# A change to a kernel

A Trainium2 kernel in raw Bass. Each change is traced through the code before it is run; then its result is given, and at the end why.

## The inputs

The reference program's inputs, by name, type and shape:

~~~text
x: float32 [4, 512, 128]
ctx_768: float32 [4, 77, 96]
mask_BxS2_bk0: bool [4, 77]
mask_BxS2_bf1: bool [4, 77]
L0_attn_A_log: float32 [64]
L0_attn_WB: float32 [64, 128]
L0_attn_WC: float32 [128, 64]
L0_attn_D: float32 [128]
L0_attn_Wg: float32 [64, 128]
L0_attn_bg: float32 [64]
L0_attn_Wout: float32 [128, 128]
L0_attn_bout: float32 [128]
L0_attn_gamma: float32 [128]
L0_attn_beta: float32 [128]
L0_xattn_Wq: float32 [128, 128]
L0_xattn_Wk: float32 [96, 128]
L0_xattn_Wv: float32 [96, 128]
L0_xattn_Wo: float32 [128, 128]
L0_ffn_k0: bool [256, 512]
L0_ffn_k1: bool [512, 512]
L0_ffn_k2: bool [512, 128]
L0_ffn_s0: float32 []
L0_ffn_s1: float32 []
L0_ffn_s2: float32 []
L1_attn_Wk: float32 [128, 128]
L1_attn_bk: float32 [128]
L1_attn_Wv: float32 [128, 128]
L1_attn_bv: float32 [128]
L1_attn_ln_g: float32 [128]
L1_attn_ln_b: float32 [128]
L1_attn_Wo: float32 [128, 128]
L1_attn_bo: float32 [128]
L1_xattn_Wq: float32 [128, 1024]
L1_xattn_Wk: float32 [96, 1024]
L1_xattn_Wv: float32 [96, 1024]
L1_xattn_Wo: float32 [1024, 128]
L1_xattn_bo: float32 [128]
L1_ffn_w_router: float32 [128, 8]
L1_ffn_wi: float32 [8, 128, 512]
L1_ffn_wo: float32 [8, 512, 128]
L2_attn_ln1_w: float32 [128]
L2_attn_ln1_b: float32 [128]
L2_attn_q_w: float32 [128, 128]
L2_attn_q_b: float32 [128]
L2_attn_k_w: float32 [128, 128]
L2_attn_k_b: float32 [128]
L2_attn_v_w: float32 [128, 128]
L2_attn_v_b: float32 [128]
L2_attn_o_w: float32 [128, 128]
L2_attn_o_b: float32 [128]
L2_attn_ln2_w: float32 [128]
L2_attn_ln2_b: float32 [128]
L2_attn_fc_w: float32 [512, 128]
L2_attn_fc_b: float32 [512]
L2_attn_proj_w: float32 [128, 512]
L2_attn_proj_b: float32 [128]
L2_xattn_ln_x_g: float32 [96]
L2_xattn_ln_x_b: float32 [96]
L2_xattn_ln_l_g: float32 [128]
L2_xattn_ln_l_b: float32 [128]
L2_xattn_qn_g: float32 [64]
L2_xattn_kn_g: float32 [64]
L2_xattn_Wq: float32 [128, 128]
L2_xattn_Wkv: float32 [256, 96]
L2_xattn_Wlkv: float32 [256, 128]
L2_xattn_Wo: float32 [128, 128]
L2_xattn_bo: float32 [128]
L2_ffn_W1: float32 [8, 128, 512]
L2_ffn_b1: float32 [8, 512]
L2_ffn_W2: float32 [8, 512, 128]
L2_ffn_b2: float32 [8, 128]
L2_ffn_Wr: float32 [128, 8]
L2_ffn_br: float32 [8]
L3_attn_w_qkv: float32 [384, 128]
L3_attn_w_r1: float32 [128, 128]
L3_attn_b_r1: float32 [128]
L3_attn_w_r2: float32 [1, 128]
L3_attn_b_r2: float32 [1]
L3_attn_w_out: float32 [128, 128]
L3_attn_b_out: float32 [128]
L3_xattn_Wq: float32 [128, 128]
L3_xattn_Wk: float32 [96, 128]
L3_xattn_Wv: float32 [96, 128]
L3_xattn_Wo: float32 [128, 128]
L3_ffn_w_gate: float32 [512, 128]
L3_ffn_w_up: float32 [512, 128]
L3_ffn_w_down: float32 [128, 512]
~~~

## The kernel

This version passes the check below. Parts that the changes do not touch are left out, as marked.

~~~python
from contextlib import ExitStack
import concourse.bass as bass
from concourse import mybir
F32 = mybir.dt.float32
BF16 = mybir.dt.bfloat16
U8 = mybir.dt.uint8
ALU = mybir.AluOpType
ACT = mybir.ActivationFunctionType
AX = mybir.AxisListType
B, T, D = 4, 512, 128
LANES = (0, 1)
P = 128
NT = T // P
CTX, CD = 77, 96
H = 16
DH = D // H
DW = 64
EPS = 1e-5
E = 8
FF = 512
FC = FF // P
CAP = 80
# ... lines 23 to 39 left out
VECTORS = [("bg", 1), ("A_log", 1), ("D", 1), ("gamma", 1), ("beta", 1), ("bout", 1),
# ... lines 41 to 43 left out
           ("qn_g", 1), ("kn_g", 1), ("xbo2", 1), ("b1", E * FC), ("b2", E),
# ... lines 45 to 51 stand in the diff
KEEP_ROW = 6 * DH
def places(columns):
    at, out = 0, {}
# ... lines 55 to 67 left out
    def link(self, ins):
        self.wait(self.mark(ins))
def rep(ap, axis, n):
    ap = ap.unsqueeze(axis)
    shape = list(ap.shape)
    shape[axis] = n
    return ap.broadcast_to(shape)
class Net:
    def __init__(self, nc, stack, dram):
        self.nc, self.stack, self.dram = nc, stack, dram
        self.w, self.loaded, self.group = {}, {}, {}
        self.layer_no = 0
        for group, columns in WEIGHTS.items():
# ... lines 81 to 90 left out
        self.ps = [stack.enter_context(nc.psum_tensor(f"psum_lane{j}", [P, 4, 512], F32)) for j in LANES]
# ... lines 92 to 96 left out
        self.half = self.sb("minus_half", [P, 4 * NT])
        self.one16 = self.sb("ones_bf16", [1, P], BF16)
        self.ident16 = self.sb("ident_bf16", [P, P], BF16)
# ... lines 100 to 118 left out
        self.group[group] = tile
        for name, (a, b) in where.items():
            self.w[name] = tile[:, a:b]
    def signals(self, names):
        names = names.split()
        assert len(names) <= len(self.pool) and len(set(names)) == len(names)
        return dict(zip(names, self.pool))
    def have(self, eng, *groups):
        for group in groups:
# ... lines 128 to 132 left out
    def tmp(self, name, shape, dtype=F32):
        return self.layer.enter_context(self.nc.sbuf_tensor(f"{name}_{self.layer_no}", shape, dtype))
# ... lines 135 to 138 left out
def vector_layernorm(k, dve, c, S, src, out, st, done, n_rows=P, tiles=NT, lanes=LANES, base=0):
# ... lines 140 to 159 left out
def pool_layernorm(k, pool, S, st, n_rows=P, tiles=NT, lanes=LANES, base=0):
# ... lines 161 to 166 left out
    def __init__(self, k, S, st, base=0, via=None, ready=None, bias=None, bank=3, yT=None,
                 bank_x=2, x_factor=1.0, y_scale=None, y_at=("tail_y", 1, 0), tile_scale=None, ready_from=0):
        self.k, self.S, self.st, self.base, self.via = k, S, st, base, via
        self.ready, self.bias, self.bank, self.yT = ready, bias, bank, yT
# ... lines 171 to 177 left out
        k, S = self.k, self.S
# ... lines 179 to 187 left out
        k, S = self.k, self.S
# ... lines 189 to 202 left out
        k, S = self.k, self.S
# ... lines 204 to 226 left out
        k, S = self.k, self.S
# ... lines 228 to 249 left out
        pool_layernorm(self.k, pool, self.S, self.st, base=self.base)
def setup(k):
    nc = k.nc
    S = k.signals("filled c16_in")
# ... lines 254 to 259 left out
        def _(sp):
            for group in ("const", "vec"):
                sp.dma_start(k.group[group][:, :], k.dram[group]).then_inc(k.loaded[group], 16)
            sp.dma_start(wide16[:, :], k.dram["const16"]).then_inc(S["c16_in"], 16)
            sp.dma_start(raw0[:, :, :], k.dram["k0"].rearrange("(a p) n -> p a n", p=P)).then_inc(k.signs_loaded, 16)
            sp.dma_start(raw1[:, :, :], k.dram["k1"].rearrange("(a p) n -> p a n", p=P)).then_inc(k.signs_loaded, 16)
            sp.dma_start(raw2[:, :, :], k.dram["k2"].rearrange("(a p) n -> p a n", p=P)).then_inc(k.signs_loaded, 16)
            for group in ("L0", "WC", "ctxw", "L1", "rows", "L1wi", "L1wo", "L2", "L2w1", "L2w2", "L3"):
                sp.dma_start(k.group[group][:, :], k.dram[group]).then_inc(k.loaded[group], 16)
        @block.gpsimd
        def _(pool):
            c = Chain(pool, S["filled"])
            c.mark(pool.memset(k.half[:, :], -0.5))
            c.mark(pool.memset(k.one16[:, :], 1.0))
            c.mark(pool.memset(k.first_pair[:, :], 1.0))
            c.mark(pool.memset(k.keep8[:, :], 0.0))
            pool.wait_ge(k.signs_loaded, 48)
            for f in range(FC):
                c.mark(pool.tensor_scalar(k.signs1[:, f, :], raw1[:, f, :], 2.0, -1.0, ALU.mult, ALU.add))
            c.wait(c.n)
        @block.vector
        def _(dve):
            k.have(dve, "const", "vec")
            dve.tensor_copy(k.ident16[:, :], k.w["ident"])
            dve.tensor_copy(k.tri16[:, :], k.w["tri"])
            dve.tensor_copy(k.ones16[:, :], k.w["ones"])
            dve.wait_ge(S["c16_in"], 16)
            dve.tensor_copy(k.c16[:, :], wide16[:, :])
            dve.wait_ge(k.signs_loaded, 48)
            dve.tensor_tensor(k.signs0[:, :], raw0[:, 0, :], raw0[:, 1, :], ALU.subtract)
            dve.tensor_scalar(k.signs2[:, :, :], raw2[:, :, :], 2.0, -1.0, ALU.mult, ALU.add)
# ... lines 291 to 293 left out
    S = k.signals("x_in xT")
# ... lines 295 to 297 left out
        def _(sp):
            for j in LANES:
                b = 2 * g + j
                one = bass.ds(b, 1)
                sp.dma_start(k.X[j][:, :, :], x[one, :, :].rearrange("a (t p) n -> p (a t) n", p=P)).then_inc(S["x_in"], 16)
            for j in LANES:
                one = bass.ds(2 * g + j, 1)
                sp.dma_start(k.ctxT[j][:, :], ctxT[one, :, :].rearrange("a p n -> p (a n)")).then_inc(S["x_in"], 16)
                sp.dma_start(k.ctx[j][:, :], ctx[one, :, :].rearrange("a p n -> p (a n)")).then_inc(S["x_in"], 16)
                for m in (0, 1):
                    sp.dma_start(k.maskrow[m][j][:, :], k.dram[f"mask{m}"][one, :]).then_inc(S["x_in"], 16)
            sp.wait_ge(S["x_in"], 16 * 10)
        @block.tensor
        def _(pe):
            k.have(pe, "const")
            pe.wait_ge(S["x_in"], 16 * 10)
            for j in LANES:
                for t in range(NT):
                    ins = pe.transpose(k.ps[j][:, 2, t * P:(t + 1) * P], k.X[j][:, t, :], k.w["ident"])
                ins.then_inc(S["xT"], 1)
        @block.scalar
        def _(act):
            for j in LANES:
                act.wait_ge(S["xT"], j + 1)
                act.activation(k.XT[j][:, :], k.ps[j][:, 2, :], ACT.Copy)
# ... lines 323 to 325 left out
    S = k.signals("stored cleared")
    with nc.Block(no_gpsimd_drain=True) as block:
        @block.sync
        def _(sp):
            for j in LANES:
                out = k.dram["out"][bass.ds(2 * g + j, 1), :, :].rearrange("a (t p) n -> p (a t) n", p=P)
                sp.dma_start(out, k.X[j][:, :, :]).then_inc(S["stored"], 16)
            sp.wait_ge(S["stored"], 32)
        @block.gpsimd
        def _(pool):
            pool.memset(k.first_pair[:, :], 0.0).then_inc(S["cleared"], 1)
            pool.wait_ge(S["cleared"], 1)
# ... lines 338 to 340 left out
    S = k.signals("pre gate scanned hT_ps hT h_tok hn hnT_ps hnT y step act_step"
                  + LN_SIGNALS + TAIL_SIGNALS)
# ... lines 343 to 424 left out
            def _(pool):
                pool_layernorm(k, pool, S, st)
                tail.gpsimd(pool)
        k.close()
def cross_attention(k, wq, wk, wv, wo, group, wide, bias=None, mask=None):
    nc, w = k.nc, k.w
    HG = 4
    GROUPS = H // HG
    UNITS = 2 * NT * GROUPS
    dh = DW if wide else DH
    inner = H * dh
    KC = inner // P
    VW = dh + 1
    SC = HG * CTX
    scale = float(dh) ** -0.5
    S = k.signals("zeros kT_ps kT kblock v_ps v vones qT_ps qT mask scores less exp pT_ps pT pv attn aT_ps aT y "
                  "step" + LN_SIGNALS + TAIL_SIGNALS)
    with k.scratch():
        st = [k.tmp(f"stats{j}", [P, NT, 10]) for j in LANES]
        kT = [k.tmp(f"kT{j}", [P, H if wide else KC, CTX]) for j in LANES]
        V = [k.tmp(f"V{j}", [CTX, H, VW]) for j in LANES]
        qT = [k.tmp(f"qT{j}", [P, KC, T]) for j in LANES]
        prob = [k.tmp(f"prob{j}", [P, 2, SC]) for j in LANES]
        pT = [k.tmp(f"pT{j}", [CTX, HG * P]) for j in LANES]
        nmax = [k.tmp(f"nmax{j}", [P, 2, HG]) for j in LANES]
        rsum = [k.tmp(f"rsum{j}", [P, H]) for j in LANES]
        attn = [k.tmp(f"attn{j}", [P, (1 if wide else NT), inner]) for j in LANES]
# ... lines 452 to 459 left out
        TURN, WEIGH, DIVIDE = 3, 4, 5
# ... lines 461 to 463 left out
        def unit(n):
            j, u = n % 2, n // 2
            return j, u, u // GROUPS, u % GROUPS
# ... lines 467 to 514 left out
                def transposes(n):
                    j, u, t, hg = unit(n)
                    pe.wait_ge(S["exp"], n + 1)
                    if n >= 2:
                        pe.wait_ge(S["pT"], n - 1)
                    for h in range(HG):
                        ins = pe.transpose(k.ps[j][0:CTX, 2, h * P:(h + 1) * P],
                                           prob[j][:, u % 2, h * CTX:(h + 1) * CTX], w["ident"])
                    ins.then_inc(S["pT_ps"], 1)
# ... lines 524 to 670 left out
            def _(pool):
                if wide:
                    for j in LANES:
                        pool.memset(kT[j][:, :, :], 0.0).then_inc(S["zeros"], 1)
                for j in LANES:
                    pool.memset(V[j][:, :, dh:VW], 1.0).then_inc(S["vones"], 1)
                tail.gpsimd(pool)
# ... lines 678 to 680 left out
    S = k.signals("signs signs1 scales h1_ps h1 h2_ps h2 yT_ps y_done step" + LN_SIGNALS + TAIL_SIGNALS)
# ... lines 682 to 685 left out
        h1 = [k.tmp(f"h1{j}", [P, FC, T]) for j in LANES]
# ... lines 687 to 691 left out
            def _(pool):
                for c in (2, 3):
                    pool.tensor_copy(w1[:, c, :], k.signs1[:, c, :]).then_inc(S["signs1"], 1)
                tail.gpsimd(pool)
# ... lines 696 to 740 left out
            def _(dve):
                k.have(dve, "vec")
                c = Chain(dve, S["step"])
                dve.tensor_scalar(sc[:, 0:1], w["s0"], 4.0, None, ALU.mult)
                dve.tensor_scalar(sc[:, 1:2], w["s1"], 2.0, None, ALU.mult).then_inc(S["scales"], 1)
                dve.tensor_copy(w0[:, :], k.signs0[:, :]).then_inc(S["signs"], 1)
                dve.tensor_copy(w1[:, 0:2, :], k.signs1[:, 0:2, :])
                dve.tensor_copy(w2[:, :, :], k.signs2[:, :, :]).then_inc(S["signs"], 1)
                tail.vector(dve, c)
# ... lines 750 to 764 left out
    for step in range(3):
# ... lines 766 to 774 left out
def l1_quaternion(k):
    nc, w = k.nc, k.w
    NQ = NT * D // 4
    S = k.signals("kv_ps square norm2 root bound memory n n_ps nT y step" + LN_SIGNALS + TAIL_SIGNALS)
# ... lines 779 to 782 left out
        sq = [k.tmp(f"sq{j}", [P, NQ, 4]) for j in LANES]
        n2 = [k.tmp(f"n2{j}", [P, NQ]) for j in LANES]
        root = [k.tmp(f"root{j}", [P, NQ]) for j in LANES]
        inv = [k.tmp(f"inv{j}", [P, NQ]) for j in LANES]
        prod = [k.tmp(f"prod{j}", [P, 4, NQ, 4]) for j in LANES]
        bound = [k.tmp(f"bound{j}", [P, NQ, 4]) for j in LANES]
        nT = [k.tmp(f"nT{j}", [P, T]) for j in LANES]
# ... lines 790 to 822 left out
            def _(act):
                k.have(act, "vec")
                for j in LANES:
                    act.wait_ge(S["norm2"], j + 1)
                    act.activation(root[j][:, :], n2[j][:, :], ACT.Sqrt).then_inc(S["root"], 1)
                for j in LANES:
                    act.wait_ge(S["n_ps"], j + 1)
                    act.activation(nT[j][:, :], k.ps[j][:, 0, :], ACT.Identity, bias=w["ln_b"],
                                   scale=w["ln_g"]).then_inc(S["nT"], 1)
                tail.scalar(act)
# ... lines 833 to 891 left out
            def _(pool):
                pool_layernorm(k, pool, S, st)
                tail.gpsimd(pool)
# ... lines 895 to 901 left out
def l1_mixture(k):
    nc, w = k.nc, k.w
    NB = 2 * NT
    SL = E * CAP
    S = k.signals("logits less exp masks cum disp taken xin h_ps h eo_ps eo gates gd ct_ps ct y_tile step"
                  + LN_SIGNALS + TAIL_SIGNALS)
# ... lines 908 to 912 left out
        mask = k.tmp("mask", [P, 2, NB, E]); mask16 = k.tmp("mask16", [P, 2, NB, E], BF16)
        gate = k.tmp("gate", [P, NB, E])
        total = k.tmp("total", [P, E, 2 * NB]); upto = k.tmp("upto", [P, E, 2 * NB])
# ... lines 916 to 919 left out
        hid = k.tmp("hid", [P, E, FC * CAP])
        eo = k.tmp("eo", [CAP, E, D])
        ct = k.tmp("ct", [CAP, 2, E * P])
        tail = Tail(k, S, st, y_at=("y_tile", NT, 0))
# ... lines 924 to 983 left out
                    ins.then_inc(S["y_tile"], 1)
# ... lines 985 to 999 left out
                        act.wait_ge(S["y_tile"], i - 1)
# ... lines 1001 to 1032 left out
                c.link(dve.tensor_tensor_scan(upto[:, :, :].rearrange("p e b -> p (e b)"), w["restart"],
                                              total[:, :, :].rearrange("p e b -> p (e b)"), 0.0, ALU.mult, ALU.add))
# ... lines 1035 to 1054 left out
            def _(pool):
                k.have(pool, "const")
                pool.wait_ge(S["gates"], 1)
                for i in range(NB):
                    for e in range(E):
                        ins = pool.tensor_scalar(gd[:, i, e * CAP:(e + 1) * CAP], w["slot"], pos[:, i, e:e + 1],
                                                 gate[:, i, e:e + 1], ALU.is_equal, ALU.mult)
                    ins.then_inc(S["gd"], 1)
                tail.gpsimd(pool)
        k.close()
def l2_linear_attention(k):
    nc, w = k.nc, k.w
    VW = DH + 1
    S = k.signals("n1 n1_ps n1T qkv_ps z expz qk vones kv_in kv_prod attn a_ps aT o_ps oT o_tok x1 n2 n2_ps n2T fc_ps h "
                  "y step" + LN_SIGNALS + TAIL_SIGNALS)
    with k.scratch():
        st = [k.tmp(f"stats{j}", [P, NT, 10]) for j in LANES]
        xn = [k.tmp(f"xn{j}", [P, NT, D]) for j in LANES]
# ... lines 1073 to 1080 left out
        rs = [k.tmp(f"rs{j}", [P, H]) for j in LANES]
        attn = [k.tmp(f"attn{j}", [P, NT, D]) for j in LANES]
# ... lines 1083 to 1227 left out
def l2_perceiver(k):
# ... lines 1229 to 1235 stand in the diff
        cn = [k.tmp(f"cn{j}", [CTX, CD]) for j in LANES]
        cnT = [k.tmp(f"cnT{j}", [CD, CTX]) for j in LANES]
        xn = [k.tmp(f"xn{j}", [P, NT, D]) for j in LANES]
        xnT = [k.tmp(f"xnT{j}", [P, T]) for j in LANES]
        ckv = [k.tmp(f"ckv{j}", [CTX, 2 * D]) for j in LANES]
        qk = [k.tmp(f"qk{j}", [P, NT, 2 * D]) for j in LANES]
        V = [k.tmp(f"V{j}", [P, NT, D]) for j in LANES]
        sq = [k.tmp(f"sq{j}", [P, NT, 2 * D]) for j in LANES]
        csq = [k.tmp(f"csq{j}", [CTX, D]) for j in LANES]
# ... lines 1245 to 1251 stand in the diff
        nmax = [k.tmp(f"nmax{j}", [P, 2]) for j in LANES]
        rs = [k.tmp(f"rs{j}", [P, 2]) for j in LANES]
# ... lines 1254 to 1259 stand in the diff
        with nc.Block(no_gpsimd_drain=True) as block:
            @block.tensor
            def _(pe):
# ... lines 1263 to 1282 left out
                for j in LANES:
# ... lines 1284 to 1289 left out
                    pe.transpose(k.ps[j][:, 2, 0:CTX], ckv[j][:, 0:D], w["ident"][0:CTX, 0:CTX]).then_inc(S["q_ps"], 1)
                pe.wait_ge(S["q_sb"], 2)
                pe.wait_ge(S["mask"], 2)
                def scores(n):
# ... lines 1294 to 1303 stand in the diff
                    j, u, t, h = unit(n)
                    pe.wait_ge(S["exp"], n + 1)
                    if n >= 2:
                        pe.wait_ge(S["pT"], n - 1)
                        pe.wait_ge(S["attn"], n - 1)
                    for b in range(NT):
                        pe.transpose(k.ps[j][:, 2, b * P:(b + 1) * P], prob[j][:, u % 2, b * P:(b + 1) * P], w["ident"])
                    pe.transpose(k.ps[j][0:CTX, 3, 0:P], prob[j][:, u % 2, T:KEYS], w["ident"]).then_inc(S["pT_ps"], 1)
                def values(n):
                    j, u, t, h = unit(n)
                    pe.wait_ge(S["pT"], n + 1)
                    pe.wait_ge(S["pTc"], n + 1)
                    out = k.ps[j][:, 3, 2 * P:2 * P + DW]
                    for b in range(NT):
                        pe.matmul(out, pT[j][:, b * P:(b + 1) * P], V[j][:, b, h * DW:(h + 1) * DW],
# ... lines 1319 to 1331 stand in the diff
                        ins = pe.transpose(k.ps[j][:, 2, t * P:(t + 1) * P], xn[j][:, t, :], w["ident"])
# ... lines 1333 to 1338 left out
            def _(act):
                k.have(act, "vec")
                for j in LANES:
                    act.wait_ge(S["cn_ps"], j + 1)
                    act.activation(cnT[j][:, :], k.ps[j][0:CD, 0, 0:CTX], ACT.Identity, bias=w["ln_x_b"][0:CD, :],
                                   scale=w["ln_x_g"][0:CD, :]).then_inc(S["cnT"], 1)
                for j in LANES:
                    act.wait_ge(S["n_ps"], j + 1)
                    act.activation(xnT[j][:, :], k.ps[j][:, 1, :], ACT.Identity, bias=w["ln_l_b"],
                                   scale=w["ln_l_g"]).then_inc(S["nT"], 1)
                for j in LANES:
                    act.wait_ge(S["qkv_ps"], j + 1)
                    act.activation(qk[j][:, :, :], k.ps[j][:, :, 0:2 * D], ACT.Copy).then_inc(S["qkv"], 1)
                act.wait_ge(S["scl"], 1)
# ... lines 1353 to 1362 stand in the diff
                        if n >= 4:
                            act.wait_ge(S["pT_ps"], n - 3)
                            act.wait_ge(S["attn"], n - 3)
# ... lines 1366 to 1377 stand in the diff
                tail.scalar(act)
            @block.vector
            def _(dve):
# ... lines 1381 to 1393 left out
                    dve.tensor_copy(ckv[j][:, :], k.ps[j][0:CTX, 2, 0:2 * D]).then_inc(S["ckv"], 1)
# ... lines 1395 to 1402 left out
                    dve.tensor_tensor(kc, kc, rep(css[j][:, :], 2, DW), ALU.mult).then_inc(S["ck"], 1)
# ... lines 1404 to 1411 left out
                for j in LANES:
                    c.wait(n[j])
                    dve.tensor_scalar(ss[j][:, :], ss[j][:, :], 1.0 / DW, 1e-16, ALU.mult,
                                      ALU.max).then_inc(S["rms"], 1)
                for j in LANES:
# ... lines 1417 to 1442 stand in the diff
                    pool.wait_ge(S["c_rms"], j + 1)
                    pool.tensor_tensor(css[j][:, :], css[j][:, :], k.half[0:CTX, 0:2], ALU.pow).then_inc(S["inv_c"], 1)
                for j in LANES:
                    pool.wait_ge(S["rms"], j + 1)
                    pool.tensor_tensor(ss[j][:, :], ss[j][:, :], k.half[:, 0:4 * NT], ALU.pow).then_inc(S["inv"], 1)
                tail.gpsimd(pool)
# ... lines 1449 to 1451 left out
    UNITS = 2 * E
    S = k.signals("logits less exp onehot o_ps oT sel b2 picked xm h_ps h_act h_dve used step"
                  + LN_SIGNALS + TAIL_SIGNALS)
# ... lines 1455 to 1577 left out
            def _(pool):
                tail.gpsimd(pool)
        k.close()
def l3_attention(k):
    nc, w = k.nc, k.w
    GROUPS, GH = 4, 4
    TILES = [(t, b) for t in range(NT) for b in range(t + 1)]
# ... lines 1585 to 1592 stand in the diff
    for g in range(GROUPS):
        STEPS.append(("maxima", g))
        for v in range(PER):
            if v == 3 and g > 0:
                STEPS.append(("results", g - 1))
            STEPS.append(("unit", g * PER + v))
        if g == 0:
            STEPS.append(None)
    STEPS += [None] * 4 + [("results", GROUPS - 1)]
# ... lines 1602 to 1616 stand in the diff
        far8 = k.tmp("far8", [P, BLOCKS])
        pmax = [k.tmp(f"part_max{j}", [P, 2, NT, GH, NT]) for j in LANES]
        nmax = [k.tmp(f"nmax{j}", [P, NT, GH]) for j in LANES]
        nmax16 = [k.tmp(f"nmax_parts{j}", [P, NT, 3, GH], BF16) for j in LANES]
        nmaxT = [k.tmp(f"nmaxT{j}", [P, T], BF16) for j in LANES]
        pT = [k.tmp(f"pT{j}", [P, 3, T]) for j in LANES]
        outT = [k.tmp(f"outT{j}", [P, T]) for j in LANES]
        rs = [k.tmp(f"rs{j}", [P, NT, GH]) for j in LANES]
        attn = [k.tmp(f"attn{j}", [P, NT, D]) for j in LANES]
        part16 = {x: [p[:, :, :].rearrange("p a n -> p (a n)").bitcast(BF16).rearrange(
# ... lines 1627 to 1629 left out
        with nc.Block(no_gpsimd_drain=True) as block:
            @block.tensor
            def _(pe):
# ... lines 1633 to 1637 left out
                for j in LANES:
# ... lines 1639 to 1641 left out
                    ins.then_inc(S["v_ps"], 1)
                pe.wait_ge(S["blk"], 1)
                pe.matmul(k.ps[0][:, 2, 0:BLOCKS], w["r1"], blk[:, :], start=True, stop=True).then_inc(S["r1"], 1)
                pe.wait_ge(S["h1"], 1)
# ... lines 1646 to 1656 stand in the diff
                            if n >= 4:
# ... lines 1658 to 1682 stand in the diff
                    if what is None:
                        return
                    bank = 1 + s % 2
                    before, m = step(s - 2)
                    if before == "unit":
                        pe.wait_ge(S["exp"], 2 * m + j + 1)
                    elif before == "maxima":
                        pe.wait_ge(S["nmaxT"], 2 * m + j + 1)
                    elif before == "results":
# ... lines 1692 to 1700 stand in the diff
                    elif what == "results":
                        pe.wait_ge(S["outT"], 2 * n + j + 1)
                        for t in range(NT):
                            ins = pe.transpose(k.ps[j][:, bank, t * P:(t + 1) * P], outT[j][:, t * P:(t + 1) * P],
                                               w["ident"])
# ... lines 1706 to 1720 stand in the diff
                        ins.then_inc(S["s2"], 1)
                def values(s, j):
                    what, u = step(s)
                    if what != "unit":
                        return
                    g, t, b = UNITS[u]
                    pe.wait_ge(S["exp"], 2 * u + j + 1)
# ... lines 1728 to 1734 stand in the diff
                for slot in range(SLOTS):
# ... lines 1736 to 1750 left out
            def _(act):
# ... lines 1752 to 1760 left out
                act.activation(h1[:, :], k.ps[0][:, 2, 0:BLOCKS], ACT.Relu, bias=w["b_r1"],
                               scale=1.0 / BLOCK).then_inc(S["h1"], 1)
# ... lines 1763 to 1765 left out
                for j in LANES:
                    act.wait_ge(S["qk"], j + 1)
                    act.activation(part16["q"][j][:, 0, :], whole["q"][j], ACT.Copy).then_inc(S["qh"], 1)
                for j in LANES:
                    act.wait_ge(S["qr"], j + 1)
# ... lines 1771 to 1777 stand in the diff
                        s = slot - AHEAD
# ... lines 1779 to 1787 stand in the diff
                            if n >= 3:
                                act.wait_ge(S["pv"], 2 * (n - 3) + j + 1)
                            act.activation(pT[j][:, n % 3, :], k.ps[j][:, bank, :], ACT.Exp).then_inc(S["exp"], 1)
                        ended, u = step(s - LAG - 1)
# ... lines 1792 to 1799 left out
                for j in LANES:
                    act.wait_ge(S["a_ps"], j + 1)
                    act.activation(pT[j][:, 0, :], k.ps[j][:, 0, :], ACT.Copy).then_inc(S["aT"], 1)
                tail.scalar(act)
            @block.vector
# ... lines 1805 to 1810 stand in the diff
                dve.wait_ge(S["blk"], 1)
                for j in LANES:
                    dve.wait_ge(S["kf"], j + 1)
                    dve.tensor_tensor(whole["k"][j][:, :], whole["k"][j][:, :], part16["k"][j][:, 0, :],
# ... lines 1815 to 1838 left out
                    dve.tensor_tensor(q, q, rep(k.keep8[:, :], 2, BLOCK), ALU.mult).then_inc(S["qk"], 1)
                for j in LANES:
                    dve.wait_ge(S["qh"], j + 1)
                    dve.tensor_tensor(whole["q"][j], whole["q"][j], part16["q"][j][:, 0, :],
                                      ALU.subtract).then_inc(S["qr"], 1)
                for j in LANES:
                    dve.wait_ge(S["qm"], j + 1)
                    dve.tensor_tensor(part16["q"][j][:, 2, :], whole["q"][j], part16["q"][j][:, 1, :],
# ... lines 1847 to 1853 stand in the diff
                        if slot < len(UNITS):
# ... lines 1855 to 1868 left out
                        what, g = step(s)
                        if what == "results":
                            dve.wait_ge(S["o_ps"], 2 * g + j + 1)
# ... lines 1872 to 1879 stand in the diff
            @block.gpsimd
            def _(pool):
                c = Chain(pool, S["astep"])
                c.mark(pool.memset(nmaxT[0][:, :], 0.0))
                c.mark(pool.memset(nmaxT[1][:, :], 0.0))
                c.mark(pool.memset(pmax[0][:, :, :, :, :], NEVER))
# ... lines 1886 to 1891 stand in the diff
                        if g > 0:
# ... lines 1893 to 1898 left out
                tail.gpsimd(pool)
# ... lines 1900 to 1906 stand in the diff
        st = [k.tmp(f"stats{j}", [P, NT, 10]) for j in LANES]
        w3 = k.group["L3"][:, -3 * FF:].rearrange("p (a n) -> p a n", a=3)
        absum = k.tmp("absum", [P, 3]); mean = k.tmp("mean", [P, 3]); inv = k.tmp("inv", [P, 3])
        scaled = k.tmp("scaled", [P, 3, FF]); tern = k.tmp("tern", [P, 3, FF], BF16)
        unround = k.tmp("unround", [P, 1])
# ... lines 1912 to 1914 left out
        xqT = [k.tmp(f"xqT{j}", [P, T], BF16) for j in LANES]
        g = [k.tmp(f"g{j}", [P, FF]) for j in LANES]
        hid = [k.tmp(f"hid{j}", [P, FF]) for j in LANES]
        hm = [k.tmp(f"hm{j}", [P, NT]) for j in LANES]; hs = [k.tmp(f"hs{j}", [P, NT]) for j in LANES]
        sd = [k.tmp(f"sd{j}", [P, NT]) for j in LANES]
# ... lines 1920 to 1925 stand in the diff
                pe.wait_ge(S["absum"], 1)
                pe.matmul(k.ps[0][:, 0, 0:3], w["ones"], absum[:, :], start=True, stop=True).then_inc(S["total"], 1)
                for j in LANES:
                    pe.wait_ge(S["quant"], j + 1)
# ... lines 1930 to 1956 left out
                    ins.then_inc(S["y_tile"], 1)
# ... lines 1958 to 1983 left out
                            act.wait_ge(S["y_tile"], n - 2)
# ... lines 1985 to 1991 left out
                dve.tensor_reduce(absum[:, :], w3, AX.X, ALU.add, apply_absolute_value=True).then_inc(S["absum"], 1)
# ... lines 1993 to 2013 left out
                dve.tensor_scalar(tern[:, :, :], scaled[:, :, :], -1.0, None, ALU.max).then_inc(S["tern"], 1)
# ... lines 2015 to 2040 left out
            def _(pool):
                pool.memset(unround[:, :], -ROUND).then_inc(S["unround"], 1)
                tail.gpsimd(pool)
        k.close()
def build(nc, dram):
    with ExitStack() as stack:
# ... lines 2047 to 2049 left out
        with nc.Fori(0, B // 2) as g:
# ... lines 2051 to 2055 left out
            cross_attention(k, w["xq1"], w["xk1"], w["xv1"], w["xo1"], "L1", wide=True, bias=w["xbo1"])
            l1_mixture(k)
            l2_linear_attention(k)
            l2_perceiver(k)
            l2_switch(k)
            l3_attention(k)
            cross_attention(k, w["xq3"], w["xk3"], w["xv3"], w["xo3"], "L3", wide=False, bias=0.0, mask=1)
            l3_bitnet(k)
            store_pair(k, g)
def layout(i):
    import numpy as np
    f32 = np.float32
# ... lines 2068 to 2078 left out
    qkv = i["L3_attn_w_qkv"]
# ... lines 2080 to 2118 left out
    row, col = np.arange(P)[:, None], np.arange(P)[None, :]
    restart = np.ones((P, E, 16), f32)
    restart[:, :, 0] = 0.0
    part.update({
        "ident": (row == col), "tri": (row <= col), "ones": np.ones((P, P)),
# ... lines 2124 to 2130 stand in the diff
        for d in range(DH):
# ... lines 2132 to 2143 stand in the diff
        arrays = [np.asarray(part[name]).astype(f32) if name in dict(CONSTS + CONSTS16) else part[name] for name, _ in columns]
# ... lines 2145 to 2155 left out
def kernel(**inputs):
# ... lines 2157 to 2161 left out
    dram, sent = {}, {}
    for name, a in arrays.items():
        a = np.ascontiguousarray(a)
        sent["in_" + name + "_dram"] = a
        dram[name] = nc.dram_tensor("in_" + name + "_dram", a.shape, mybir.dt.from_np(a.dtype),
# ... lines 2167 to 2170 left out
~~~

## The check

Each version is built for the chip and then run in the instruction-level simulator with its race detector on. The run must end, and the outputs must be finite and agree with the reference within bounds. A version can fail by a data race, a semaphore race, a deadlock, NaN or inf, wrong values, a read of memory that it has not written, or a refusal by the build. The simulator fills memory that was never written with NaN and refuses most reads of bytes that still belong to an earlier tile.

## Change 1, to the kernel above

~~~diff
--- before.py
+++ after.py
@@ -45,7 +45,7 @@
            ("b_r1", 1), ("b_r2", 1), ("b_out", 1)]
 ROWS = [("bk1", 128), ("bv1", 128), ("bqkv2", 384), ("br", 8)]
 CONSTS = [("ident", P), ("tri", P), ("ones", P), ("headmask", H), ("rpos", NT), ("slot", CAP),
-          ("down8", E), ("restart", 16 * E)]
+          ("down8", E), ("low", 1), ("high", 1), ("restart", 16 * E)]
 CONSTS16 = [("pick", 2 * 4 * 3 * P), ("extra", P), ("ones_of", 4 * P), ("causal", P)]
 PARTS_Q = (0, 0, 1, 0, 2, 1)
 PARTS_K = (0, 1, 0, 2, 0, 1)
@@ -1229,7 +1229,7 @@
     nc, w = k.nc, k.w
     KEYS = T + CTX
     UNITS = 2 * NT * 2
-    S = k.signals("cn n cn_ps cnT n_ps nT ckv_ps ckv qkv_ps qkv v sq rms inv inv_c c_rms qk ck q_ps q_sb scl mask scores max "
+    S = k.signals("zeros cn n cn_ps cnT n_ps nT ckv_ps ckv qkv_ps qkv v sq rms inv inv_c c_rms qk ck q_ps q_sb scl mask scores max "
                   "exp pT_ps pT pTc pv attn a_ps aT y step" + LN_SIGNALS + TAIL_SIGNALS)
     with k.scratch():
         st = [k.tmp(f"stats{j}", [P, NT, 10]) for j in LANES]
@@ -1245,7 +1245,7 @@
         ss = [k.tmp(f"ss{j}", [P, 4 * NT]) for j in LANES]
         css = [k.tmp(f"css{j}", [CTX, 2]) for j in LANES]
         qT = [k.tmp(f"qT{j}", [P, T]) for j in LANES]
-        kT = [k.tmp(f"kT{j}", [P, KEYS]) for j in LANES]
+        kT = [k.tmp(f"kT{j}", [P, 2, KEYS]) for j in LANES]
         mrow = [k.tmp(f"mrow{j}", [1, CTX], BF16) for j in LANES]
         qg = k.tmp("qg", [P, 1])
         prob = [k.tmp(f"prob{j}", [P, 2, KEYS]) for j in LANES]
@@ -1254,6 +1254,7 @@
         pT = [k.tmp(f"pT{j}", [P, T]) for j in LANES]
         pTc = [k.tmp(f"pTc{j}", [CTX, P]) for j in LANES]
         tail = Tail(k, S, st, base=4, via=1, ready="y", bias=w["xbo2"], yT=xnT)
+        TURN, WEIGH, DIVIDE = 2, 3, 4
         def unit(n):
             j, u = n % 2, n // 2
             return j, u, u // 2, u % 2
@@ -1294,10 +1295,9 @@
                     j, u, t, h = unit(n)
                     if n >= 2:
                         pe.wait_ge(S["exp"], n - 1)
-                    r = slice(DW * h, DW * h + DW)
-                    q = qT[j][r, t * P:(t + 1) * P]
-                    pe.matmul(k.ps[j][:, 0, :], q, kT[j][r, 0:T], start=True, stop=True)
-                    pe.matmul(k.ps[j][:, 1, 0:CTX], q, kT[j][r, T:KEYS], start=True, stop=False)
+                    q = qT[j][:, t * P:(t + 1) * P]
+                    pe.matmul(k.ps[j][:, 0, :], q, kT[j][:, h, 0:T], start=True, stop=True)
+                    pe.matmul(k.ps[j][:, 1, 0:CTX], q, kT[j][:, h, T:KEYS], start=True, stop=False)
                     pe.matmul(k.ps[j][:, 1, 0:CTX], k.one16[:, :], mrow[j][:, :], start=False,
                               stop=True).then_inc(S["scores"], 1)
                 def transposes(n):
@@ -1319,13 +1319,13 @@
                                   start=(b == 0), stop=False)
                     pe.matmul(out, pTc[j][:, :], ckv[j][:, D + h * DW:D + (h + 1) * DW], start=False,
                               stop=True).then_inc(S["pv"], 1)
-                for n in range(UNITS + 2):
+                for n in range(UNITS + WEIGH):
                     if n < UNITS:
                         scores(n)
-                    if 0 <= n - 1 < UNITS:
-                        transposes(n - 1)
-                    if 0 <= n - 2 < UNITS:
-                        values(n - 2)
+                    if 0 <= n - TURN < UNITS:
+                        transposes(n - TURN)
+                    if n >= WEIGH:
+                        values(n - WEIGH)
                 for j in LANES:
                     pe.wait_ge(S["attn"], UNITS - 1 + j)
                     for t in range(NT):
@@ -1353,10 +1353,20 @@
                 for j in LANES:
                     act.wait_ge(S["q_ps"], j + 1)
                     act.activation(qT[j][:, :], k.ps[j][:, 0, :], ACT.Copy, scale=qg[:, :])
-                    act.activation(kT[j][:, 0:T], k.ps[j][:, 1, :], ACT.Copy, scale=w["kn_g"])
-                    act.activation(kT[j][:, T:KEYS], k.ps[j][:, 2, 0:CTX], ACT.Copy,
-                                   scale=w["kn_g"]).then_inc(S["q_sb"], 1)
-                for n in range(UNITS + 1):
+                    act.wait_ge(S["zeros"], j + 1)
+                    for h in range(2):
+                        r = slice(DW * h, DW * h + DW)
+                        act.activation(kT[j][r, h, 0:T], k.ps[j][r, 1, :], ACT.Copy, scale=w["kn_g"][r])
+                        ins = act.activation(kT[j][r, h, T:KEYS], k.ps[j][r, 2, 0:CTX], ACT.Copy, scale=w["kn_g"][r])
+                    ins.then_inc(S["q_sb"], 1)
+                for n in range(UNITS + TURN):
+                    m = n - TURN
+                    if m >= 0:
+                        j, u, t, h = unit(m)
+                        act.wait_ge(S["pT_ps"], m + 1)
+                        if m >= 2:
+                            act.wait_ge(S["pv"], m - 1)
+                        act.activation(pT[j][:, :], k.ps[j][:, 2, :], ACT.Copy).then_inc(S["pT"], 1)
                     if n < UNITS:
                         j, u, t, h = unit(n)
                         act.wait_ge(S["max"], n + 1)
@@ -1366,12 +1376,6 @@
                         act.activation(prob[j][:, u % 2, :], k.ps[j][:, 0:2, :].rearrange("p b n -> p (b n)")[:, 0:KEYS],
                                        ACT.Exp, bias=nmax[j][:, u % 2:u % 2 + 1],
                                        accum_out=rs[j][:, u % 2:u % 2 + 1]).then_inc(S["exp"], 1)
-                    if n >= 1:
-                        j, u, t, h = unit(n - 1)
-                        act.wait_ge(S["pT_ps"], n)
-                        if n - 1 >= 2:
-                            act.wait_ge(S["pv"], n - 2)
-                        act.activation(pT[j][:, :], k.ps[j][:, 2, :], ACT.Copy).then_inc(S["pT"], 1)
                 for j in LANES:
                     act.wait_ge(S["a_ps"], j + 1)
                     act.activation(qT[j][:, :], k.ps[j][:, 2, :], ACT.Copy).then_inc(S["aT"], 1)
@@ -1417,26 +1421,32 @@
                     dve.wait_ge(S["inv"], j + 1)
                     both = qk[j][:, :, :].rearrange("p t (h d) -> p (t h) d", d=DW)
                     dve.tensor_tensor(both, both, rep(ss[j][:, :], 2, DW), ALU.mult).then_inc(S["qk"], 1)
-                for n in range(UNITS + 2):
+                for n in range(UNITS + DIVIDE):
+                    m = n - DIVIDE
+                    if m >= 0:
+                        j, u, t, h = unit(m)
+                        dve.wait_ge(S["pv"], m + 1)
+                        c.link(dve.reciprocal(rs[j][:, u % 2:u % 2 + 1], rs[j][:, u % 2:u % 2 + 1]))
+                        dve.tensor_scalar(xn[j][:, t, h * DW:(h + 1) * DW], k.ps[j][:, 3, 2 * P:2 * P + DW],
+                                          rs[j][:, u % 2:u % 2 + 1], None, ALU.mult).then_inc(S["attn"], 1)
                     if n < UNITS:
                         j, u, t, h = unit(n)
                         dve.wait_ge(S["scores"], n + 1)
                         dve.tensor_reduce(nmax[j][:, u % 2:u % 2 + 1],
                                           k.ps[j][:, 0:2, :].rearrange("p b n -> p (b n)")[:, 0:KEYS], AX.X, ALU.max,
                                           negate=True).then_inc(S["max"], 1)
-                    if 0 <= n - 1 < UNITS:
-                        j, u, t, h = unit(n - 1)
-                        dve.wait_ge(S["pT_ps"], n)
+                    m = n - TURN
+                    if 0 <= m < UNITS:
+                        j, u, t, h = unit(m)
+                        dve.wait_ge(S["pT_ps"], m + 1)
+                        if m >= 2:
+                            dve.wait_ge(S["pv"], m - 1)
                         dve.tensor_copy(pTc[j][:, :], k.ps[j][0:CTX, 3, 0:P]).then_inc(S["pTc"], 1)
-                    if n >= 2:
-                        j, u, t, h = unit(n - 2)
-                        dve.wait_ge(S["pv"], n - 1)
-                        c.link(dve.reciprocal(rs[j][:, u % 2:u % 2 + 1], rs[j][:, u % 2:u % 2 + 1]))
-                        dve.tensor_scalar(xn[j][:, t, h * DW:(h + 1) * DW], k.ps[j][:, 3, 2 * P:2 * P + DW],
-                                          rs[j][:, u % 2:u % 2 + 1], None, ALU.mult).then_inc(S["attn"], 1)
                 tail.vector(dve, c)
             @block.gpsimd
             def _(pool):
+                for j in LANES:
+                    pool.memset(kT[j][:, :, :], 0.0).then_inc(S["zeros"], 1)
                 pool_layernorm(k, pool, S, st, n_rows=CTX, tiles=1)
                 pool_layernorm(k, pool, S, st, base=2)
                 for j in LANES:
@@ -1585,8 +1595,8 @@
     UNITS = [(g, t, b) for g in range(GROUPS) for t, b in TILES]
     PER = len(TILES)
     BLOCKS, BLOCK = 8, 64
-    ROWS = 64
-    S = k.signals("q_ps k_ps v_ps v_ones v blk r1 h1 r2 rows kf kr km ksplit qf qk qh qr qm qsplit"
+    HALF = 64
+    S = k.signals("q_ps k_ps zeros pick v_ps v_ones v blk r1 h1 r2 rows kf kr km ksplit qf qk qh qr qm qsplit"
                   " picked in_act in_dve s1 part_max nmax nmax_parts nmax_ps nmaxT s2 exp pv outT o_ps attn"
                   " a_ps aT y step astep" + LN_SIGNALS + TAIL_SIGNALS)
     STEPS = []
@@ -1602,15 +1612,14 @@
     AHEAD = PER + 4
     LAG = 2
     SLOTS = AHEAD + len(STEPS)
-    def first(g):
-        return 8 * (g // 2) + g % 2
-    def half(g):
-        return 64 * (g % 2)
     def step(s):
         return STEPS[s] if 0 <= s < len(STEPS) and STEPS[s] else (None, 0)
     with k.scratch():
         st = [k.tmp(f"stats{j}", [P, NT, 10]) for j in LANES]
-        op16 = {x: [k.tmp(f"{x}_operand{j}", [P, H // 2, T], BF16) for j in LANES] for x in "qk"}
+        q16 = [k.tmp(f"q_operand{j}", [P, H // 2, T], BF16) for j in LANES]
+        room = [k.group["L2w1"], k.group["L2w2"]]
+        k16 = [r[:, :].bitcast(BF16).rearrange("p (h n) -> p h n", h=H) for r in room]
+        pick = k.tmp("pick_all_rows", [P, 2, H // 2, 3 * P], BF16)
         row16 = {x: k.tmp(f"{x}_row", [P, T], BF16) for x in "qk"}
         VA = [k.tmp(f"values{j}", [P, NT, H * (DH + 1) + 32 - DH - 1]) for j in LANES]
         blk = k.tmp("blk", [P, BLOCKS]); h1 = k.tmp("h1", [P, BLOCKS]); new8 = k.tmp("new8", [P, BLOCKS])
@@ -1646,11 +1655,10 @@
                 pe.matmul(k.ps[1][:, 2, 0:BLOCKS], w["r2"], h1[:, :], start=True, stop=True).then_inc(S["r2"], 1)
                 pe.wait_ge(S["rows"], 1)
                 pe.wait_ge(S["qf"], 2)
+                pe.wait_ge(S["pick"], 1)
                 n = 0
                 for x in "kq":
-                    pick = w["pick"].rearrange("p (x v a n) -> p x v a n", x=2, v=4, a=3)
                     for c in range(H // 2):
-                        at = 64 * (c // 4)
                         for j in LANES:
                             if c == 0:
                                 pe.wait_ge(S[x + "split"], j + 1)
@@ -1658,25 +1666,25 @@
                                 pe.wait_ge(S[("in_act", "in_dve")[j]], (n - 4) // 2 + 1)
                             out = k.ps[j][:, c % 2, :]
                             for a in range(3):
-                                pe.matmul(out, pick[at:at + 64, "qk".index(x), c % 4, a, :],
-                                          part16[x][j][at:at + 64, a, :], start=(a == 0), stop=False)
-                            pe.matmul(out, w["extra"][at:at + 64, :], row16[x][at:at + 64, :], start=False,
+                                pe.matmul(out, pick[:, "qk".index(x), c, a * P:(a + 1) * P], part16[x][j][:, a, :],
+                                          start=(a == 0), stop=False)
+                            pe.matmul(out, w["extra"], row16[x][:, :], start=False,
                                       stop=True).then_inc(S["picked"], 1)
                             n += 1
                 for j in LANES:
                     pe.wait_ge(S[("in_act", "in_dve")[j]], n // 2)
+                pe.wait_ge(S["zeros"], 4)
                 def sweep1(i, j):
                     g, t, b = UNITS[i]
-                    r = half(g)
                     if i >= 1:
                         pe.wait_ge(S["part_max"], 2 * (i - 1) + j + 1)
-                    for h in range(GH):
-                        c = first(g) // 2 + h
-                        out = k.ps[j][:, 0, h * P:(h + 1) * P]
-                        ins = pe.matmul(out, op16["q"][j][r:r + ROWS, c, t * P:(t + 1) * P],
-                                        op16["k"][j][r:r + ROWS, c, b * P:(b + 1) * P], start=True, stop=(b < t))
+                    for h in range(0, GH, 2):
+                        out = k.ps[j][:, 0, h * P:(h + 2) * P]
+                        ins = pe.matmul(out, q16[j][:, (GH * g + h) // 2, t * P:(t + 1) * P],
+                                        k16[j][:, GH * g + h:GH * g + h + 2, b * P:(b + 1) * P],
+                                        start=True, stop=(b < t))
                         if b == t:
-                            ins = pe.matmul(out, k.ident16[:, :], w["causal"], start=False, stop=True)
+                            ins = pe.matmul(out, k.ident16[:, :], rep(w["causal"], 1, 2), start=False, stop=True)
                     ins.then_inc(S["s1"], 1)
                 def sweep2(s, j):
                     what, n = step(s)
@@ -1692,9 +1700,8 @@
                         pe.wait_ge(S["attn"], 2 * m + j + 1)
                     if what == "maxima":
                         pe.wait_ge(S["nmax_parts"], 2 * n + j + 1)
-                        r = half(n)
                         for t in range(NT):
-                            ins = pe.matmul(k.ps[j][r:r + 3 * GH, bank, t * P:(t + 1) * P],
+                            ins = pe.matmul(k.ps[j][0:3 * GH, bank, t * P:(t + 1) * P],
                                             nmax16[j][:, t, :, :].rearrange("p a h -> p (a h)"), k.ident16[:, :],
                                             start=True, stop=True)
                         ins.then_inc(S["nmax_ps"], 1)
@@ -1706,15 +1713,13 @@
                         ins.then_inc(S["o_ps"], 1)
                     else:
                         g, t, b = UNITS[n]
-                        r = half(g)
                         ones = w["ones_of"].rearrange("p (h n) -> p h n", h=GH)
                         pe.wait_ge(S["nmaxT"], 2 * g + j + 1)
                         for h in range(GH):
-                            c = first(g) // 2 + h
                             out = k.ps[j][:, bank, h * P:(h + 1) * P]
-                            pe.matmul(out, op16["k"][j][r:r + ROWS, c, b * P:(b + 1) * P],
-                                      op16["q"][j][r:r + ROWS, c, t * P:(t + 1) * P], start=True, stop=False)
-                            ins = pe.matmul(out, ones[r:r + ROWS, h, :], nmaxT[j][r:r + ROWS, t * P:(t + 1) * P],
+                            pe.matmul(out, k16[j][:, GH * g + h, b * P:(b + 1) * P],
+                                      q16[j][:, (GH * g + h) // 2, t * P:(t + 1) * P], start=True, stop=False)
+                            ins = pe.matmul(out, ones[:, h, :], nmaxT[j][:, t * P:(t + 1) * P],
                                             start=False, stop=(b < t))
                             if b == t:
                                 ins = pe.matmul(out, w["causal"], k.ident16[:, :], start=False, stop=True)
@@ -1728,7 +1733,7 @@
                     if t == 0 and g > 0:
                         pe.wait_ge(S["outT"], 2 * (g - 1) + j + 1)
                     for h in range(GH):
-                        v = (DH + 1) * (first(g) + 2 * h)
+                        v = (DH + 1) * (GH * g + h)
                         ins = pe.matmul(k.ps[j][32 * h:32 * h + 32, 3, t * P:(t + 1) * P], VA[j][:, b, v:v + 32],
                                         pT[j][:, u % 3, h * P:(h + 1) * P], start=(b == 0), stop=(b == t))
                     ins.then_inc(S["pv"], 1)
@@ -1771,7 +1776,12 @@
                     act.activation(part16["q"][j][:, 1, :], whole["q"][j], ACT.Copy).then_inc(S["qm"], 1)
                 for n, (x, c) in enumerate((x, c) for x in "kq" for c in range(H // 2)):
                     act.wait_ge(S["picked"], 2 * n + 1)
-                    act.activation(op16[x][0][:, c, :], k.ps[0][:, c % 2, :], ACT.Copy).then_inc(S["in_act"], 1)
+                    if x == "q":
+                        ins = act.activation(q16[0][:, c, :], k.ps[0][:, c % 2, :], ACT.Copy)
+                    else:
+                        act.activation(k16[0][0:HALF, 2 * c, :], k.ps[0][0:HALF, c % 2, :], ACT.Copy)
+                        ins = act.activation(k16[0][HALF:P, 2 * c + 1, :], k.ps[0][HALF:P, c % 2, :], ACT.Copy)
+                    ins.then_inc(S["in_act"], 1)
                 act.wait_ge(S["astep"], 4)
                 for slot in range(AHEAD, SLOTS):
                     for j in LANES:
@@ -1779,9 +1789,8 @@
                         what, n = step(s)
                         bank = 1 + s % 2
                         if what == "maxima":
-                            r = half(n)
                             act.wait_ge(S["nmax_ps"], 2 * n + j + 1)
-                            act.activation(nmaxT[j][r:r + 3 * GH, :], k.ps[j][r:r + 3 * GH, bank, :],
+                            act.activation(nmaxT[j][0:3 * GH, :], k.ps[j][0:3 * GH, bank, :],
                                            ACT.Copy).then_inc(S["nmaxT"], 1)
                         elif what == "unit":
                             act.wait_ge(S["s2"], 2 * n + j + 1)
@@ -1805,6 +1814,9 @@
             def _(dve):
                 k.have(dve, "vec", "const")
                 c = Chain(dve, S["step"])
+                four = w["pick"].rearrange("p (x v n) -> p x v n", x=2, v=4)
+                dve.tensor_scalar(pick[:, :, 0:4, :], four, w["low"], None, ALU.mult)
+                dve.tensor_scalar(pick[:, :, 4:8, :], four, w["high"], None, ALU.mult).then_inc(S["pick"], 1)
                 dve.wait_ge(S["kf"], 1)
                 dve.tensor_reduce(blk[:, :], whole["k"][0][:, :].rearrange("p (b n) -> p b n", n=BLOCK), AX.X,
                                   ALU.add).then_inc(S["blk"], 1)
@@ -1847,7 +1859,12 @@
                                       ALU.subtract).then_inc(S["qsplit"], 1)
                 for n, (x, ch) in enumerate((x, ch) for x in "kq" for ch in range(H // 2)):
                     dve.wait_ge(S["picked"], 2 * n + 2)
-                    dve.tensor_copy(op16[x][1][:, ch, :], k.ps[1][:, ch % 2, :]).then_inc(S["in_dve"], 1)
+                    if x == "q":
+                        ins = dve.tensor_copy(q16[1][:, ch, :], k.ps[1][:, ch % 2, :])
+                    else:
+                        dve.tensor_copy(k16[1][0:HALF, 2 * ch, :], k.ps[1][0:HALF, ch % 2, :])
+                        ins = dve.tensor_copy(k16[1][HALF:P, 2 * ch + 1, :], k.ps[1][HALF:P, ch % 2, :])
+                    ins.then_inc(S["in_dve"], 1)
                 dve.wait_ge(S["astep"], 4)
                 for slot in range(SLOTS):
                     for j in LANES:
@@ -1872,8 +1889,8 @@
                             o = k.ps[j][:, 1 + s % 2, :].rearrange("p (t h n) -> p t h n", t=NT, h=GH)
                             c.link(dve.reciprocal(rs[j][:, :, :], o[:, :, :, DH]))
                             for t in range(NT):
-                                heads = attn[j][:, t, :].rearrange("p (a h two d) -> p a two h d", a=2, h=GH, two=2)
-                                ins = dve.tensor_tensor(heads[:, g // 2, g % 2], o[:, t, :, 0:DH],
+                                heads = attn[j][:, t, GH * g * DH:GH * (g + 1) * DH]
+                                ins = dve.tensor_tensor(heads.rearrange("p (h d) -> p h d", d=DH), o[:, t, :, 0:DH],
                                                         rep(rs[j][:, t, :], 2, DH), ALU.mult)
                             ins.then_inc(S["attn"], 1)
                 tail.vector(dve, c)
@@ -1886,6 +1903,13 @@
                 c.mark(pool.memset(pmax[1][:, :, :, :, :], NEVER))
                 pool.memset(VA[0][:, :, :], 1.0)
                 pool.memset(VA[1][:, :, :], 1.0).then_inc(S["v_ones"], 1)
+                pool.wait_ge(S["v_ones"], 1)
+                for j in LANES:
+                    pairs = room[j][:, :].rearrange("p (c two n) -> p c two n", c=H // 2, two=2)
+                    pool.memset(pairs[HALF:P, :, 0, :], 0.0).then_inc(S["zeros"], 1)
+                    pool.wait_ge(S["zeros"], 2 * j + 1)
+                    pool.memset(pairs[0:HALF, :, 1, :], 0.0).then_inc(S["zeros"], 1)
+                    pool.wait_ge(S["zeros"], 2 * j + 2)
                 for g in range(GROUPS):
                     for j in LANES:
                         pool.wait_ge(S["nmax"], 2 * g + j + 1)
@@ -1900,7 +1924,7 @@
         k.close()
 def l3_bitnet(k):
     nc, w = k.nc, k.w
-    S = k.signals("absum total unround tern quant x_ps xqT gu_ps silu hid hscale hq hq_ps hqT y_tile step"
+    S = k.signals("reloaded absum total unround tern quant x_ps xqT gu_ps silu hid hscale hq hq_ps hqT y_tile step"
                   + LN_SIGNALS + TAIL_SIGNALS)
     UNITS = 2 * NT
     with k.scratch():
@@ -1920,6 +1944,11 @@
         hqT = [k.tmp(f"hqT{j}", [P, FC, P], BF16) for j in LANES]
         tail = Tail(k, S, st, y_at=("y_tile", 1, UNITS - 2), tile_scale=sd)
         with nc.Block(no_gpsimd_drain=True) as block:
+            @block.sync
+            def _(sp):
+                for group in ("L2w1", "L2w2"):
+                    sp.dma_start(k.group[group][:, :], k.dram[group]).then_inc(S["reloaded"], 16)
+                sp.wait_ge(S["reloaded"], 32)
             @block.tensor
             def _(pe):
                 k.have(pe, "const")
@@ -2124,7 +2153,7 @@
         "headmask": row // DH == np.arange(H)[None, :],
         "rpos": (np.arange(NT)[None, :] * P + row + 1.0) ** -0.5,
         "slot": np.broadcast_to(np.arange(CAP), (P, CAP)), "down8": np.broadcast_to(E - np.arange(E), (P, E)),
-        "restart": restart.reshape(P, -1),
+        "restart": restart.reshape(P, -1), "low": row < 64, "high": row >= 64,
     })
     pick = np.zeros((2, 8, DH, 2, 4, 3, 2, 64), f32)
     for head in range(8):
@@ -2132,12 +2161,12 @@
             for qk, pattern in enumerate((PARTS_Q, PARTS_K)):
                 for run, a_part in enumerate(pattern):
                     pick[:, head, d, qk, head // 2, a_part, head % 2, run * DH + d] = 1.0
-    ones_of = np.zeros((2, 64, 4, P), f32)
+    ones_of = np.zeros((P, 4, P), f32)
     for head in range(4):
         for a_part in range(3):
-            ones_of[:, a_part * 4 + head, head] = 1.0
+            ones_of[a_part * 4 + head, head] = 1.0
     part.update({
-        "pick": pick.reshape(P, -1), "extra": (col % 64 == KEEP_ROW) & (row % 64 == 0),
+        "pick": pick.reshape(P, -1), "extra": (col % 64 == KEEP_ROW) & (row == 0),
         "ones_of": ones_of.reshape(P, -1), "causal": np.where(col <= row, 0.0, -NEVER),
     })
     def pack(columns):
~~~

### Trace

1. Hunks in order.
   - Constants: `low` and `high`, one fp32 column each, are added to CONSTS.
   - Perceiver: gains signal `zeros`. `kT` becomes `[P, 2, KEYS]`. `TURN, WEIGH, DIVIDE = 2, 3, 4` re-time the PE, ACT and DVE loops. Pool zeroes `kT`.
   - l3_attention: gains `zeros` and `pick`. `op16` gives way to `q16` and to `k16`, a bf16 view of the L2w1 and L2w2 tiles. `pick` is expanded to 8 chunks, matmuls take all 128 rows, heads are grouped as `GH * g + h`, and `nmaxT` uses rows 0:12 only.
   - l3_bitnet: SP reloads L2w1 and L2w2 under `reloaded`.
   - layout: `extra`, `ones_of`, `low` and `high`.

2. Perceiver `kT` contents. Pool runs `pool.memset(kT[j][:, :, :], 0.0).then_inc(S["zeros"], 1)` with no wait before it. ACT waits `zeros` j+1, then writes rows r = 0:64 of h=0 and 64:128 of h=1. Could a score read an unwritten row? The memset covers both planes, and PE waits `q_sb` 2 before any score. `qT` holds both heads over 128 rows, and the foreign head meets zeros, so the product is unchanged. `w["kn_g"][r]` is [64,1] on the same partitions as its input. Indexing fewer axes than the AP has already occurs in the old `heads[:, g // 2, g % 2]`. Closed.

3. Perceiver progress, UNITS = 16. PE trip n does scores(n), transposes(n-2), values(n-3). ACT trip n does copy(n-2), exp(n). DVE trip n does divide(n-4), max(n), pTc(n-2).
   - n=0,1: scores, max and exp run for units 0 and 1.
   - n=2: scores(2) needs `exp` 1, and transposes(0) needs `exp` 1. ACT then copies unit 0, and DVE does max(2) and pTc(0).
   - n=3: scores(3) needs `exp` 2, transposes(1) needs `exp` 2, and values(0) needs `pT` 1 and `pTc` 1, both from trip 2.
   - n=4: transposes(2) needs `pT` 1 and `attn` 1. `attn` 1 is the top of DVE trip 4 and needs `pv` 1, given by values(0) on PE trip 3.
   - Does DVE's divide, now placed before max(n), close a cycle? divide(n-4) needs only PE trip n-1. That trip needs copy(n-3) from ACT trip n-1 and pTc(n-3) from DVE trip n-1, both earlier. No cycle.
   - Middle, n=10: transposes(8) needs `exp` 9, `pT` 7 and `attn` 7; divide(6) waits `pv` 7 from values(6) on PE trip 9.
   - Last: PE n=18 runs values(15), ACT ends at n=17 with copy(15), DVE ends at n=19 with divide(15). `n >= WEIGH` never reaches unit 16.

4. Perceiver reuse of buffers.
   - Banks 0 and 1: scores(n) waits `exp` n-1, so exp(n-2) and, before it, max(n-2) have read them.
   - Bank 2: transposes(m) waits `pT` m-1.
   - Bank 3: it waits `attn` m-1. values(m) waits `pTc` m+1, so DVE is not reading that bank when PE writes it. The Trainium skill's PSUM page makes any such overlap an error even on other columns, so the wait must cover the whole bank; it does, for both columns 0:P and 2P onward. pTc(m-2) is itself ahead of `pv` m-1 and hence of `attn` m-1.
   - `pT` and `pTc`: both writers wait `pv` m-1. The DVE wait is newly explicit.
   - `prob` and `rs` slot u%2: exp(n) waits `pT_ps` n-3 and `attn` n-3, freeing unit n-4. `nmax` is freed through `scores` and `exp` n-1.
   - End: the lane waits are `attn` 15 and 16, covering units 14 and 15. Closed.

5. l3 `pick`. Rows of the numpy array are (half, head, d). Low rows belong to chunks 0..3, high rows to 4..7. `pick[:, :, 0:4, :]` takes `low`, `4:8` takes `high`, so chunk c keeps just the rows the former slice `at:at + 64` chose. Each row is n = 3*128 = 384 wide, matching `a * P`. DVE has `const` and writes both pieces; the second increments `pick`, which PE waits on. The DVE queue is strict FIFO. `row16` and `part16` were formerly read over both halves, so a full-height read reaches no new bytes. `extra` now has one row set, `row == 0`; without that change the keep row would count twice. Closed.

6. l3 `k16` storage. Does the view fit? Switch weights at E=8, FF=512, D=128 come to 4096 values a partition for each of the two groups; as fp32 that is 8192 bf16 = 16 heads of 512. The group packing lines are left out. The `pairs` view has n=256 fp32, equal to one head of 512 bf16, so plane 0 is even heads and plane 1 odd heads.
   - Data: `k16[0][0:HALF, 2 * c]` and `[HALF:P, 2 * c + 1]`. Zeros: `[HALF:P, even]` and `[0:HALF, odd]`. Disjoint bytes and complete together.
   - PE waits `in_act`/`in_dve` at n//2 = 8 + 8 = 16, then `zeros` 4. Pool's increments 1, 2, 3, 4 are each waited in turn, so every threshold has one meaning.
   - For k chunks two copies read a bank before one increment; it sits on the second, and both queues are FIFO.

7. Who still needs the weights? l2_switch is an earlier layer of the same iteration, and the next use is l2_switch of the next one. l3_bitnet's SP issues two DMAs on `reloaded` and waits 32, the sum of both, so the shared semaphore's partial counts, of which the Trainium skill's DMA page warns, do not matter. The DMAs follow l3_attention and a further cross-attention layer. No compute in bitnet is seen using either group. Closed on printed lines.

8. l3 sweeps. `sweep1` uses h = 0, 2: q chunk (4g+h)//2 against heads 4g+h and 4g+h+1; output is 256 columns in one bank. For g=0, h=0 it is chunk 0, heads 0,1; for g=3, h=2 it is chunk 7, heads 14,15. Each half's foreign rows are zero in k. Does the second `start=True` damage the first group? It clears bits only after the first pair and its causal matmul are finished, and nothing adds to them later. The moving operand is [P,2,128] against a flat [P,256] output; element counts agree, though a builder shape rule would be unseen. `rep(w["causal"], 1, 2)` is a step-0 read of the same size.

9. `nmaxT` loses its two halves. Can ACT write group g+1 over rows PE still reads for group g? Steps put all units of g before `("maxima", g + 1)` on PE. ACT waits `nmax_ps` 2n+j+1, raised by a PE matmul after those reads; the Trainium skill's tensor engine page states that matmuls start and complete in program order. So group g's reads have finished. Rows 12:127 stay at the memset 0.0, and `ones_of` is zero there; rows a*4+h match `(a h)`. The overwrite suspicion closes.

10. Values and results. `v = (DH + 1) * (GH * g + h)` peaks at 135, and 135+32 = 167 is the row length 16*9+23. `attn` columns 32g to 32g+32 in (h d) order match head order. The regrouping is applied in all uses.

11. Space and signals. l3 drops 32 KiB of `op16` for 16 KiB of `q16` and 12 KiB of `pick`, a net fall. Perceiver grows 4,712 bytes; its total cannot be formed. l3 needs two more signals; the pool's size is left out.

12. Ranking: no fault is established. The riskiest access is the single-buffered `nmaxT` write, closed by `act.wait_ge(S["nmax_ps"], 2 * n + j + 1)`; next is the borrowed weight tile, closed by `sp.wait_ge(S["reloaded"], 32)`. What remains is an unseen build limit on signals, space or the 3-D moving operand. Forecast: the check is met.

Verdict before the run: it passes the check (chance of passing: 83 in 100).

### Result

The version passed the check.

## Why change 1 passed

A near version failed with a data race:

~~~text
RaceCondition: Serialization hazard (Pool instruction with Q7 core 4 writing SBUF partitions 64-79 then Pool instruction with Q7 core 0 writing SBUF partitions 64-79): the earlier instruction is Pool instruction #137 and engine Pool is only synchronized with Pool instructions through #131 when the current instruction issues; two Q7 cores both reading, or both writing, the same 16 SBUF partitions at the same time can corrupt data and hang the Pool engine (seen on trn2 hardware). Make the Pool engine wait for the earlier instruction's completion before it issues the current one.
Earlier instruction:
[cut]
~~~

From that version to this one:

~~~diff
--- before.py
+++ after.py
@@ -1904,8 +1904,11 @@
                 pool.memset(VA[0][:, :, :], 1.0)
                 pool.memset(VA[1][:, :, :], 1.0).then_inc(S["v_ones"], 1)
+                pool.wait_ge(S["v_ones"], 1)
                 for j in LANES:
                     pairs = room[j][:, :].rearrange("p (c two n) -> p c two n", c=H // 2, two=2)
                     pool.memset(pairs[HALF:P, :, 0, :], 0.0).then_inc(S["zeros"], 1)
+                    pool.wait_ge(S["zeros"], 2 * j + 1)
                     pool.memset(pairs[0:HALF, :, 1, :], 0.0).then_inc(S["zeros"], 1)
+                    pool.wait_ge(S["zeros"], 2 * j + 2)
                 for g in range(GROUPS):
                     for j in LANES:
@@ -2086,4 +2089,6 @@
             l2_switch(k)
             l3_attention(k)
+            cross_attention(k, w["xq3"], w["xk3"], w["xv3"], w["xo3"], "L3", wide=False, bias=0.0, mask=1)
+            l3_bitnet(k)
             store_pair(k, g)
 def layout(i):
~~~

The easiest place to break was the zeroing of the borrowed weight tiles. `pool.memset(pairs[HALF:P, :, 0, :], 0.0)` starts at partition 64, while the memsets of `VA` before it and of `pairs[0:HALF, :, 1, :]` after it start at partition 0. By the settled rule, Q7 cores are counted from the operand's start partition, so core 0 writes partitions 64-79 in the first, and core 4 writes those same partitions in a full-height memset.

The message states the rule that decides: two Q7 cores may not both be writing the same 16 partitions at once, whatever the bytes. The GPSIMD page adds that consecutive Pool instructions are no barrier between cores.

The near version lacked all three waits. Its message, core 4 first and core 0 second on partitions 64-79, fits the last full-height memset, `VA[1]`, followed by lane 0's `pairs[HALF:P, ...]`; the pair is likely, as the message does not name the lines.

`pool.wait_ge(S["v_ones"], 1)` orders that pair. `pool.wait_ge(S["zeros"], 2 * j + 1)` holds Pool until the offset memset has completed, which guards any later Pool work that starts at partition 0 and reaches past partition 63. The memset right after it, on partitions 0 to 63, shares no partitions with it, so the hazard does not call for a wait between those two, nor for `2 * j + 2` at the turn to lane 1. The two layer calls also added in that diff lie outside the message.

On a chip. No chip run of this version is shown, and a pass in the simulator leaves that open.

The trace in hindsight. The deciding place was only brushed: step 6 treats the Pool waits as bookkeeping, "each waited in turn, so every threshold has one meaning", and its "Disjoint bytes" compares the ACT and DVE copies with Pool's zeros. Both remarks are true, but neither closes the hazard, since disjoint bytes in the same partitions still collide between cores; the `v_ones` wait is never examined.

Step 12 is false in "The riskiest access is the single-buffered `nmaxT` write": the riskiest was the partition-64 Pool memset.

Step 3 is false in "That trip needs copy(n-3) from ACT trip n-1 and pTc(n-3) from DVE trip n-1": PE trip n-1 runs values(n-4), which waits `pT` and `pTc` at n-3, so it needs copy(n-4) from ACT trip n-2 and pTc(n-4) from DVE trip n-2. Its conclusion, no cycle, still holds.

Steps 6, 7 and 11 rest partly on left-out lines (group packing, pool size, other users). The pass settles the doubts over signals, space and the `[P,2,128]` moving operand for this build and simulator.

To carry over. When a change adds Pool instructions whose operands start at different partitions, map each to its Q7 cores from its own start partition and look for a completion wait between neighbours that share 16 partitions, even where their bytes are disjoint.
